# Edge-count windows: new schedule beside the hidden layer, steps of two units for sparse windows, and regrouped mask turns

A Trainium2 kernel in raw Bass, reviewed for correctness before it was run.

## The reference

~~~python
import numpy as np
import jax
import jax.numpy as jnp
def _softmax(x, axis=-1):
    return jax.nn.softmax(x, axis=axis)
def _gelu(x):
    return jax.nn.gelu(x, approximate=True)
def _silu(x):
    return jax.nn.silu(x)
def _sigmoid(x):
    return jax.nn.sigmoid(x)
def _layernorm(x, axis=-1, eps=1e-05):
    m = jnp.mean(x, axis=axis, keepdims=True)
    v = jnp.var(x, axis=axis, keepdims=True)
    return (x - m) / jnp.sqrt(v + eps)
def _scatter_add(tgt, idx, src, axis=0):
    return tgt.at[idx].add(src)
def _segment_sum(src, seg, n):
    return jax.ops.segment_sum(src, seg, n)
kernel_name = 'mk_gps_d1_gnn_r8_af257c'
def setup_inputs(seed: int=0):
    np.random.seed(seed)
    _w = jnp.asarray
    def _rec_inputs():
        import jax
        import jax.numpy as jnp
        _gk = jax.random.key(seed)
        x = -0.0001126 + 1 * jax.random.normal(jax.random.fold_in(_gk, 1), (1250, 768), jnp.float32)
        src = jax.random.randint(jax.random.fold_in(_gk, 2), (20000,), 0, 1250, jnp.int32)
        dst = jnp.minimum((1250 * jax.random.uniform(jax.random.fold_in(_gk, 3), (20000,)) ** 2.0).astype(jnp.int32), 9999)
        _o = jnp.argsort(dst, stable=True)
        src = src[_o]
        dst = dst[_o]
        edge_weight1 = -0.00472126 + 0.997171 * jax.random.normal(jax.random.fold_in(_gk, 13), (20000, 1), jnp.float32)
        return (x, src, dst, edge_weight1)
    x, src, dst, edge_weight1 = _rec_inputs()
    def _L0_gnn_setup():
        import jax, jax.numpy as jnp
        import numpy as np
        N, E, D, H, C = (1250, 12500, 768, 4, 192)
        NEG_SLOPE = 0.2
        def gat_conv(x, src, dst, W, a_src, a_dst, b):
            h = (x @ W).reshape(N, H, C)
            as_n = (h * a_src).sum(-1)
            ad_n = (h * a_dst).sum(-1)
            e = jax.nn.leaky_relu(as_n[src] + ad_n[dst], NEG_SLOPE)
            m = jax.ops.segment_max(e, dst, num_segments=N)
            p = jnp.exp(e - m[dst])
            s = jax.ops.segment_sum(p, dst, num_segments=N)
            alpha = p / (s[dst] + 1e-16)
            out = jax.ops.segment_sum(alpha[:, :, None] * h[src], dst, num_segments=N)
            return out.reshape(N, H * C) + b
        key = jax.random.key(seed)
        ks = jax.random.split(key, 16)
        w = lambda k, shape: jax.random.normal(k, shape, dtype=jnp.float32) * 0.02
        inp = {}
        inp['x'] = jax.random.normal(ks[0], (N, D), dtype=jnp.float32)
        inp['edge_index'] = jax.random.randint(ks[1], (2, E), 0, N, dtype=jnp.int32)
        inp['batch'] = jnp.zeros((N,), dtype=jnp.int32)
        inp['edge_attr'] = jax.random.normal(ks[2], (E, 1), dtype=jnp.float32)
        inp['W_ah'] = w(ks[3], (D, D))
        inp['b_ah'] = jnp.zeros((D,), jnp.float32)
        for i in range(3):
            inp[f'W{i}'] = w(ks[4 + 3 * i], (D, H * C))
            inp[f'a_src{i}'] = w(ks[5 + 3 * i], (H, C))
            inp[f'a_dst{i}'] = w(ks[6 + 3 * i], (H, C))
            inp[f'b{i}'] = jnp.zeros((H * C,), jnp.float32)
        inp['W_out'] = w(ks[13], (3 * D, D))
        inp['b_out'] = jnp.zeros((D,), jnp.float32)
        return inp
    _L0_gnn_all = _L0_gnn_setup()
    _L0_gnn_in = {k: v for k, v in _L0_gnn_all.items() if k in ('W_ah', 'b_ah', 'W0', 'a_src0', 'a_dst0', 'b0', 'W1', 'a_src1', 'a_dst1', 'b1', 'W2', 'a_src2', 'a_dst2', 'b2', 'W_out', 'b_out')}
    del _L0_gnn_all
    def _L0_mix_setup():
        import jax, jax.numpy as jnp
        import numpy as np
        NUM_HEADS = 12
        DIM = 768
        HEAD_DIM = DIM // NUM_HEADS
        key = jax.random.key(seed)
        k1, k2, k3, k4 = jax.random.split(key, 4)
        B, N, C = (4, 1024, DIM)
        x = jax.random.normal(k1, (B, N, C), dtype=jnp.float32)
        W_qkv = jax.random.normal(k2, (3 * C, C), dtype=jnp.float32) * (1.0 / np.sqrt(C))
        W_proj = jax.random.normal(k3, (C, C), dtype=jnp.float32) * (1.0 / np.sqrt(C))
        b_proj = jax.random.normal(k4, (C,), dtype=jnp.float32) * 0.01
        return {'x': x, 'W_qkv': W_qkv, 'W_proj': W_proj, 'b_proj': b_proj}
    _L0_mix_all = _L0_mix_setup()
    _L0_mix_in = {k: v for k, v in _L0_mix_all.items() if k in ('W_qkv', 'W_proj', 'b_proj')}
    del _L0_mix_all
    def _L0_ffn_setup():
        import jax, jax.numpy as jnp
        import numpy as np
        NUM_EXPERTS = 4
        TOPK = 1
        TEMPERATURE = 1.0
        NORM_TOPK_PROB = True
        N_CLS = 1
        N_REL = 4
        key = jax.random.key(seed)
        ks = jax.random.split(key, 7)
        B, N_total, D, r, E = (64, 1029, 768, 64, NUM_EXPERTS)
        x = jax.random.normal(ks[0], (B, N_total, D), dtype=jnp.float32)
        Wd = jax.random.normal(ks[1], (r, D), dtype=jnp.float32) * (1.0 / np.sqrt(D))
        Wg = jax.random.normal(ks[2], (E, r), dtype=jnp.float32) * (1.0 / np.sqrt(r))
        We = jax.random.normal(ks[3], (E, r, r), dtype=jnp.float32) * (1.0 / np.sqrt(r))
        be = jax.random.normal(ks[4], (E, r), dtype=jnp.float32) * 0.01
        Wu = jax.random.normal(ks[5], (D, r), dtype=jnp.float32) * (1.0 / np.sqrt(r))
        gamma = jnp.ones((D,), dtype=jnp.float32)
        return {'x': x, 'Wd': Wd, 'Wg': Wg, 'We': We, 'be': be, 'Wu': Wu, 'gamma': gamma}
    _L0_ffn_all = _L0_ffn_setup()
    _L0_ffn_in = {k: v for k, v in _L0_ffn_all.items() if k in ('Wd', 'Wg', 'We', 'be', 'Wu', 'gamma')}
    del _L0_ffn_all
    return {'x': x, 'src': src, 'dst': dst, 'edge_weight1': edge_weight1, 'L0_gnn_W_ah': _L0_gnn_in['W_ah'], 'L0_gnn_b_ah': _L0_gnn_in['b_ah'], 'L0_gnn_W0': _L0_gnn_in['W0'], 'L0_gnn_a_src0': _L0_gnn_in['a_src0'], 'L0_gnn_a_dst0': _L0_gnn_in['a_dst0'], 'L0_gnn_b0': _L0_gnn_in['b0'], 'L0_gnn_W1': _L0_gnn_in['W1'], 'L0_gnn_a_src1': _L0_gnn_in['a_src1'], 'L0_gnn_a_dst1': _L0_gnn_in['a_dst1'], 'L0_gnn_b1': _L0_gnn_in['b1'], 'L0_gnn_W2': _L0_gnn_in['W2'], 'L0_gnn_a_src2': _L0_gnn_in['a_src2'], 'L0_gnn_a_dst2': _L0_gnn_in['a_dst2'], 'L0_gnn_b2': _L0_gnn_in['b2'], 'L0_gnn_W_out': _L0_gnn_in['W_out'], 'L0_gnn_b_out': _L0_gnn_in['b_out'], 'L0_mix_W_qkv': _L0_mix_in['W_qkv'], 'L0_mix_W_proj': _L0_mix_in['W_proj'], 'L0_mix_b_proj': _L0_mix_in['b_proj'], 'L0_ffn_Wd': _L0_ffn_in['Wd'], 'L0_ffn_Wg': _L0_ffn_in['Wg'], 'L0_ffn_We': _L0_ffn_in['We'], 'L0_ffn_be': _L0_ffn_in['be'], 'L0_ffn_Wu': _L0_ffn_in['Wu'], 'L0_ffn_gamma': _L0_ffn_in['gamma']}
def reference(x, src, dst, edge_weight1, L0_gnn_W_ah, L0_gnn_b_ah, L0_gnn_W0, L0_gnn_a_src0, L0_gnn_a_dst0, L0_gnn_b0, L0_gnn_W1, L0_gnn_a_src1, L0_gnn_a_dst1, L0_gnn_b1, L0_gnn_W2, L0_gnn_a_src2, L0_gnn_a_dst2, L0_gnn_b2, L0_gnn_W_out, L0_gnn_b_out, L0_mix_W_qkv, L0_mix_W_proj, L0_mix_b_proj, L0_ffn_Wd, L0_ffn_Wg, L0_ffn_We, L0_ffn_be, L0_ffn_Wu, L0_ffn_gamma):
    import jax
    import jax.numpy as jnp
    def _L0_gnn_ref(x, edge_index, batch, edge_attr, W_ah, b_ah, W0, a_src0, a_dst0, b0, W1, a_src1, a_dst1, b1, W2, a_src2, a_dst2, b2, W_out, b_out):
        import jax, jax.numpy as jnp
        import numpy as np
        N, E, D, H, C = (1250, 12500, 768, 4, 192)
        NEG_SLOPE = 0.2
        def gat_conv(x, src, dst, W, a_src, a_dst, b):
            h = (x @ W).reshape(N, H, C)
            as_n = (h * a_src).sum(-1)
            ad_n = (h * a_dst).sum(-1)
            e = jax.nn.leaky_relu(as_n[src] + ad_n[dst], NEG_SLOPE)
            m = jax.ops.segment_max(e, dst, num_segments=N)
            p = jnp.exp(e - m[dst])
            s = jax.ops.segment_sum(p, dst, num_segments=N)
            alpha = p / (s[dst] + 1e-16)
            out = jax.ops.segment_sum(alpha[:, :, None] * h[src], dst, num_segments=N)
            return out.reshape(N, H * C) + b
        loops = jnp.arange(N, dtype=edge_index.dtype)
        src = jnp.concatenate([edge_index[0], loops])
        dst = jnp.concatenate([edge_index[1], loops])
        x1 = jax.nn.relu(x @ W_ah + b_ah)
        xs = [jax.nn.relu(gat_conv(x1, src, dst, W, a_s, a_d, b)) for W, a_s, a_d, b in ((W0, a_src0, a_dst0, b0), (W1, a_src1, a_dst1, b1), (W2, a_src2, a_dst2, b2))]
        node_emb = jnp.concatenate(xs, axis=1)
        return jax.nn.relu(node_emb @ W_out + b_out)
    def _L0_mix_ref(x, W_qkv, W_proj, b_proj):
        import jax, jax.numpy as jnp
        import numpy as np
        NUM_HEADS = 12
        DIM = 768
        HEAD_DIM = DIM // NUM_HEADS
        B, N, C = x.shape
        H, D = (NUM_HEADS, HEAD_DIM)
        qkv = x @ W_qkv.T
        qkv = qkv.reshape(B, N, 3, H, D).transpose(2, 0, 3, 1, 4)
        q, k, v = (qkv[0], qkv[1], qkv[2])
        q = jax.nn.elu(q) + 1.0
        k = jax.nn.elu(k) + 1.0
        k_sum = k.sum(axis=-2)
        kv = jnp.einsum('bhnd,bhne->bhde', k, v)
        numerator = jnp.einsum('bhnd,bhde->bhne', q, kv)
        denominator = jnp.einsum('bhnd,bhd->bhn', q, k_sum)
        out = numerator / (denominator[..., None] + 1e-06)
        out = out.transpose(0, 2, 1, 3).reshape(B, N, C)
        out = out @ W_proj.T + b_proj
        return out
    def _L0_ffn_ref(x, Wd, Wg, We, be, Wu, gamma):
        import jax, jax.numpy as jnp
        import numpy as np
        NUM_EXPERTS = 4
        TOPK = 1
        TEMPERATURE = 1.0
        NORM_TOPK_PROB = True
        N_CLS = 1
        N_REL = 4
        h = jax.nn.gelu(jnp.einsum('bnd,rd->bnr', x, Wd), approximate=False)
        cls_tok = h[:, :N_CLS, :]
        rel_tok = h[:, N_CLS:N_CLS + N_REL, :]
        t = h[:, N_CLS + N_REL:, :]
        B, N, r = t.shape
        logits = jnp.einsum('bnr,er->bne', t, Wg) / TEMPERATURE
        scores = jax.nn.softmax(logits, axis=-1)
        topk_w, topk_idx = jax.lax.top_k(scores, TOPK)
        if TOPK > 1 and NORM_TOPK_PROB:
            topk_w = topk_w / jnp.sum(topk_w, axis=-1, keepdims=True)
        expert_all = jnp.einsum('bnr,esr->bnes', t, We) + be
        idx_b = jnp.broadcast_to(topk_idx[..., None], (B, N, TOPK, r))
        sel = jnp.take_along_axis(expert_all, idx_b, axis=2)
        combine = jnp.sum(sel * topk_w[..., None], axis=2)
        full = jnp.concatenate([cls_tok, rel_tok, t + combine], axis=1)
        return jnp.einsum('bnr,dr->bnd', full, Wu) * gamma
    edge_index = jnp.stack([src, dst])
    batch0 = jnp.zeros((1250,), jnp.int32)
    xn = _layernorm(x, axis=-1)
    x = x + _L0_gnn_ref(xn, edge_index, batch0, edge_weight1, L0_gnn_W_ah, L0_gnn_b_ah, L0_gnn_W0, L0_gnn_a_src0, L0_gnn_a_dst0, L0_gnn_b0, L0_gnn_W1, L0_gnn_a_src1, L0_gnn_a_dst1, L0_gnn_b1, L0_gnn_W2, L0_gnn_a_src2, L0_gnn_a_dst2, L0_gnn_b2, L0_gnn_W_out, L0_gnn_b_out) + _L0_mix_ref(xn[None], L0_mix_W_qkv, L0_mix_W_proj, L0_mix_b_proj)[0]
    x = x + _L0_ffn_ref(_layernorm(x, axis=-1)[None], L0_ffn_Wd, L0_ffn_Wg, L0_ffn_We, L0_ffn_be, L0_ffn_Wu, L0_ffn_gamma)[0]
    return x
_drawn_inputs = setup_inputs
def setup_inputs(seed=0):
    import zlib
    import numpy as np
    out = dict(_drawn_inputs(seed))
    spreads = {'L0_gnn_b_ah': (0.0, 0.438),
     'L0_gnn_b0': (0.0, 0.286),
     'L0_gnn_b1': (0.0, 0.295),
     'L0_gnn_b2': (0.0, 0.299),
     'L0_gnn_b_out': (0.0, 0.1),
     'L0_ffn_gamma': (1.0, 0.2)}
    factors = {'L0_gnn_a_src0': 57.777,
     'L0_gnn_a_dst0': 64.0,
     'L0_gnn_a_src1': 64.0,
     'L0_gnn_a_dst1': 64.0,
     'L0_gnn_a_src2': 54.928,
     'L0_gnn_a_dst2': 64.0,
     'L0_mix_b_proj': 3.913,
     'L0_ffn_be': 8.0}
    for name, (base, spread) in spreads.items():
        noise = np.random.default_rng([zlib.crc32(name.encode()), seed]).standard_normal(out[name].shape)
        drawn = base * np.exp(spread * noise) if base else spread * noise
        out[name] = jnp.asarray(drawn.astype(out[name].dtype))
    for name, factor in factors.items():
        out[name] = (out[name] * factor).astype(out[name].dtype)
    return out
~~~

## The kernel before

This version passed the check below.

Parts that the change does not touch are left out, as marked.

~~~python
from contextlib import ExitStack
import concourse.bass as bass
from concourse import mybir
F32 = mybir.dt.float32
F32R = mybir.dt.float32r
BF16 = mybir.dt.bfloat16
FP16 = mybir.dt.float16
I16 = mybir.dt.int16
I32 = mybir.dt.int32
U8 = mybir.dt.uint8
ALU = mybir.AluOpType
ACT = mybir.ActivationFunctionType
AX = mybir.AxisListType
N = 1250
P = 125
NT = N // P
D = 768
KT = D // 128
LAYERS = 3
HL = 4
C = D // HL
HEADS = LAYERS * HL
PAIRS = HEADS // 2
PC = 2 * C
PK = PC // 128
E = 20000
ET = E // P
CE = 4
WD = 50
NW = N // WD
WN = WD * NT
HALF = ET // 2
R = 64
EX = 4
CLS = 5
EPS = 1e-5
SLOPE = 0.2
def whole(n):
    return -(-n // 32) * 32
ROW = 4 * N
X1_AT = whole(2 * NT * N)
MASK_AT = whole(X1_AT + KT * ROW)
XN_AT = whole(MASK_AT + NT * N)
XL_AT = whole(XN_AT + KT * ROW)
STAGE_AT = whole(XL_AT + KT * ROW)
ACC_AT = MASK_AT + 4 * 3008
ARENA = 206720
PROJ = (PAIRS - 1,) + tuple(range(PAIRS - 1))
CH = [(0, 418), (418, 416), (834, 416)]
XCH = [(0, 2 * P), (2 * P, 4 * P), (6 * P, 4 * P)]
DH = 64
# ... lines 52 to 58 left out
def by_rows(engine, out, in_, sem):
    engine.dma_start(out[0:112], in_[0:112]).then_inc(sem, 16)
    engine.dma_start(out[112:P], in_[112:P]).then_inc(sem, 16)
def split_matmul(nc, psum, stationary, moving, first, last):
    (s_high, s_low), (m_high, m_low) = stationary, moving
    nc.tensor.matmul(psum, s_high, m_high, start=first, stop=False)
    nc.tensor.matmul(psum, s_high, m_low, start=False, stop=False)
    return nc.tensor.matmul(psum, s_low, m_high, start=False, stop=last)
def build(nc, x, src_t, dst_t, dst_c, w_ah, b_ah, w_turned, a_block, w_pair, b_gat, w_out, b_out,
          w_qkv, w_proj, b_proj, w_down, w_route, b_exp, w_up, gamma, out):
    def scratch(name, shape):
        return nc.dram_tensor("scratch_" + name, shape, F32, kind="Internal").ap()
# ... lines 71 to 76 left out
    with ctx:
        def sb(name, shape, dt=F32):
            return ctx.enter_context(nc.sbuf_tensor(name, shape, dt))
# ... lines 80 to 95 left out
        amax = sb("amax", [P, HEADS, NT])
        reach_row = sb("reach_row", [1, NW * 2], I32)
        psum = ctx.enter_context(nc.psum_tensor("psum", [128, 8 * 512], F32))
        def bank(b):
# ... lines 100 to 105 left out
        res_out = [ctx.enter_context(nc.semaphore(f"res_out{i}")) for i in range(4)]
        wproj_in = [ctx.enter_context(nc.semaphore(f"wproj_in{i}")) for i in range(2)]
# ... lines 108 to 117 left out
def front(nc, g):
    at, x1T, cnt, mask, xnh, xnl, ab, acol, ncol = (g[k] for k in "at x1T cnt mask xnh xnl ab acol ncol".split())
    ident, ones, bank = (g[k] for k in "ident ones bank".split())
    with ExitStack() as ctx:
        def sb(name, shape, dt=F32):
            return ctx.enter_context(nc.sbuf_tensor(name, shape, dt))
        def sem(name):
            return ctx.enter_context(nc.semaphore(name))
        S = STAGE_AT
# ... lines 127 to 130 left out
        chunk_f = at("chunk_f", MASK_AT + 2048, [HALF, 2 * P])
        node_i = at("node_i", X1_AT, [P, WN], I32)
        has = [at(f"has{m}", o, [P, NT, 5 * WD], BF16) for m, o in enumerate((S + 18432, S + 23456, MASK_AT))]
        WS = S + 30720
        w_high = [at(f"wah_high{o}", WS + 3072 * o, [128, KT, 128], F32R) for o in range(KT)]
# ... lines 136 to 138 left out
        Z = WS + 3072 * 2 * KT
        src_i, dst_i = at("src_i", Z, [P, ET], I32), at("dst_i", Z + 640, [P, ET], I32)
        src_f, dst_f = at("src_f", Z + 1280, [P, ET + 2 * CE]), at("dst_f", Z + 1952, [P, ET + 2 * CE])
        tile_f = at("tile_f", Z, [P, ET + 2 * CE])
        hot_part = [at(f"hot_part{q}", Z + 512 * q, [P, 2, 128], BF16) for q in range(CE // 2)]
        hot_pair = [at(f"hot_pair{e}", Z + o, [P, WN], BF16) for e, o in enumerate((1024, 8192, 9216, 10240))]
        first_pair = [[at(f"first_pair{e}", whole(X1_AT + ROW * e + 3000), [P, WN], BF16) for e in range(CE)],
                      [at(f"later_pair{e}", S + 1024 * e, [P, WN], BF16) for e in range(CE)]]
        first_part = [[at(f"first_part{q}", whole(X1_AT + ROW * (CE + q) + 3000), [P, 2, 128], BF16) for q in range(CE // 2)],
                      [at(f"later_part{q}", S + 1024 * CE + 512 * q, [P, 2, 128], BF16) for q in range(CE // 2)]]
        wa = at("wa", Z + 2624, [128, KT, 2 * HEADS])
        place = at("place", Z + 3200, [P, WN], FP16)
        part_h, pair_f = at("part_h", Z + 4224, [P, ET + 2 * CE], FP16), at("pair_f", Z + 4896, [P, ET + 2 * CE])
        eye_part = at("eye_part", Z + 5568, [P, 3 * P + 1], BF16)
        eye_pair = at("eye_pair", Z + 6336, [P, 512], BF16)
# ... lines 154 to 157 left out
        minus_low = sb("minus_low", [HEADS, 1])
        start_i, start = sb("start_i", [NW, 1], I32), sb("start", [NW, 2])
        unit_no_i, unit_no = at("unit_no_i", MASK_AT + 1024, [NW, ET], I32), at("unit_no", MASK_AT + 3072, [NW, ET])
        lowest_in, highest_in = at("lowest_in", MASK_AT + 11264, [NW, ET]), at("highest_in", MASK_AT + 4096, [NW, ET])
        in_reach = at("in_reach", MASK_AT + 1024, [NW, ET])
        reach_f, reach = sb("reach_f", [NW, 2]), sb("reach", [NW, 2], I32)
        stats = sb("stats", [P, 2, 2, 6])
        moments = sb("moments", [P, NT, 2])
        rstd, std, eps, shift = sb("rstd", [P, NT]), sb("std", [P, NT]), sb("eps", [P, 1]), sb("shift", [P, NT])
        root = sb("root", [P, 1])
        x_in = [sem(f"x_in{i}") for i in range(6)]
        raw_in = [sem(f"raw_in{i}") for i in range(3)]
        (edges_in, shift_ready, low_ready, xl_ready, a_low, bias_in, reach_in, wq_in, wq_ready, wT_in, blk_in, waT_full, waT_ready, wa_full, wa_ready) = (
            sem(s) for s in "edges_in shift_ready low_ready xl_ready a_low bias_in reach_in wq_in wq_ready wT_in blk_in waT_full waT_ready wa_full wa_ready".split())
        const_ready, reach_ready, scores_out = (sem(s) for s in "const_ready reach_ready scores_out".split())
        xn_ready, xt_full, xt_free, x1_full, x1_free = (sem(s) for s in "xn_ready xt_full xt_free x1_full x1_free".split())
        ab_full, at_full, at_ready = (sem(s) for s in "ab_full at_full at_ready".split())
        first_ready, first_free, hot_ready, hot_free, ct_full, ct_ready, turn_full, turn_free, dve_own, pool_own = (
            sem(s) for s in "first_ready first_free hot_ready hot_free ct_full ct_ready turn_full turn_free dve_own pool_own".split())
        eps_ready, ends_ready, ends_in, ab_taken = sem("eps_ready"), sem("ends_ready"), sem("ends_in"), sem("ab_taken")
        var_ready, std_ready = sem("var_ready"), sem("std_ready")
        block = ctx.enter_context(nc.Block())
        X1 = tuple((c, o) for c in range(len(XCH)) for o in range(KT))
        XL = (4, 12, 2 * NT)
        LAYER_AT, TURNED_AT = {7: 0, 9: 1, 11: 2}, {8: 0, 10: 1, 12: 2}
        BESIDE = {8 + j: {3: 2 * j, KT: 2 * j + 1} for j in range(5)}
        BESIDE.update({13 + j: {2: 10 + 3 * j, 4: 11 + 3 * j, KT: 12 + 3 * j} for j in range(4)})
        BESIDE[17] = {3: 22, KT: 23}
        TAKEN = 8
        WINDOWS = tuple(range(NW - 1, -1, -1))
        MASKED_AT = {10: 0, 11: 1, 12: 2, 13: 3, 15: 4, 16: 5, 18: 6, 21: 7, 23: 8, 24: 9}
        LOADS = (0, 13)
        def reaches(n, engine):
            first, last = (WINDOWS[12], WINDOWS[0]) if n == 0 else (0, WINDOWS[13])
            _, ends_of = nc.values_load_multi_w_load_instructions(
                g["reach_row"][0:1, 2 * first:2 * last + 2], engines=(engine,), min_val=0, max_val=ET,
                skip_runtime_bounds_check_because="VectorE has bound both ends of each reach to the units there are")
            return {w: ends_of[2 * (w - first):2 * (w - first) + 2] for w in range(first, last + 1)}
        SCORED, HAS = 9, (1, 0, 2, 1, 0)
        LOW_AT = NW - 1
        TURNS = ((2, 0, 4), (3, 4, 4), (7, 8, 2))
        @block.sync
        def _(sp):
            def x_rows(t):
                if t >= 6:
                    sp.wait_ge(x_in[t % 6], 32)
                by_rows(sp, xN[:, t, :], g["x"][t * P:(t + 1) * P, :], x_in[t % 6])
            def hidden_weights(o):
                sp.dma_start(w_raw[o][:, :, :], g["w_ah"][o]).then_inc(raw_in[o % 3], 16)
            def turned_half(q):
                sp.dma_start(wT[q if q < 4 else q - 2][:, :, :], g["w_turned"][q // 2, q % 2]).then_inc(wT_in, 16)
            x_rows(0)
            x_rows(1)
            x_rows(2)
            hidden_weights(0)
            x_rows(3)
            hidden_weights(1)
# ... lines 215 to 232 left out
            for k, row in enumerate((lowest_in, highest_in)):
                sp.dma_start(row[:, :], g["dram_ends"][k].partition_broadcast(NW)).then_inc(ends_in, 16)
            sp.wait_ge(xt_full, 12)
            sp.wait_ge(wT_in, 32)
# ... lines 237 to 252 left out
        def _(pool):
            own = Counter(pool, pool_own)
            nc.gpsimd.iota(node_i[:, :], pattern=[[1, WN]], base=0, channel_multiplier=0).then_inc(const_ready, 1)
            nc.gpsimd.iota(start_i[:, :], pattern=[[0, 1]], base=0, channel_multiplier=WD).then_inc(const_ready, 1)
            nc.gpsimd.iota(unit_no_i[:, :], pattern=[[1, ET]], base=0, channel_multiplier=0).then_inc(const_ready, 1)
            own.done(nc.gpsimd.memset(ident[:, :], 0.0))
# ... lines 259 to 277 left out
        def _(dve):
# ... lines 279 to 293 left out
            for t in range(NT):
# ... lines 295 to 303 left out
                if t == 1:
                    dve.wait_ge(const_ready, 7)
                    own.done(nc.vector.tensor_copy(place[:, :], node_i[:, :]))
                if t == 6:
                    dve.wait_ge(edges_in, 48)
                    own.done(nc.vector.tensor_copy(chunk_f[:, :], chunk_i[:, :]))
                    own.done(nc.vector.tensor_copy(src_f[:, 0:ET], src_i[:, :]))
                    own.done(nc.vector.tensor_copy(dst_f[:, 0:ET], dst_i[:, :]))
                    own.done(nc.vector.memset(src_f[:, ET:ET + 2 * CE], 0.0))
                    own.done(nc.vector.memset(dst_f[:, ET:ET + 2 * CE], -1.0))
                    units_of = chunk_f[:, :].rearrange("c (u p) -> c u p", u=2)
                    own.done(nc.vector.tensor_reduce(ends[:, 0, :], units_of, axis=AX.X, op=ALU.min))
                    nc.vector.tensor_reduce(ends[:, 1, :], units_of, axis=AX.X, op=ALU.max).then_inc(ends_ready, 1)
                if t == 7:
                    own.done(nc.vector.tensor_scalar(tile_f[:, :], src_f[:, :], float(P), None, ALU.is_ge))
                    for j in range(2, NT):
                        own.done(nc.vector.scalar_tensor_tensor(tile_f[:, :], src_f[:, :], float(P * j), tile_f[:, :],
                                                                op0=ALU.is_ge, op1=ALU.add))
                    own.done(nc.vector.scalar_tensor_tensor(part_h[:, :], tile_f[:, :], -float(P), src_f[:, :], op0=ALU.mult, op1=ALU.add))
                    own.done(nc.vector.scalar_tensor_tensor(pair_f[:, :], dst_f[:, :], float(NT), tile_f[:, :], op0=ALU.mult, op1=ALU.add))
            for i in range(2 * NT - 4, 2 * NT):
                low_part(i)
            own.done(nc.vector.tensor_copy(start[:, 0:1], start_i[:, :]))
            own.done(nc.vector.tensor_scalar(start[:, 1:2], start[:, 0:1], float(WD), None, ALU.add))
            own.done(nc.vector.tensor_copy(unit_no[:, :], unit_no_i[:, :]))
            dve.wait_ge(ends_in, 48)
            own.done(nc.vector.tensor_scalar(in_reach[:, :], lowest_in[:, :], start[:, 1:2], None, ALU.is_lt))
            own.done(nc.vector.scalar_tensor_tensor(in_reach[:, :], highest_in[:, :], start[:, 0:1], in_reach[:, :],
                                                    op0=ALU.is_ge, op1=ALU.mult))
            far = float(2 * ET)
            own.done(nc.vector.tensor_scalar(in_reach[:, :], in_reach[:, :], -1.0, -far, ALU.add, ALU.mult))
            own.done(nc.vector.tensor_tensor(lowest_in[:, :], unit_no[:, :], in_reach[:, :], ALU.add))
            own.done(nc.vector.tensor_tensor(highest_in[:, :], unit_no[:, :], in_reach[:, :], ALU.subtract))
            own.done(nc.vector.tensor_reduce(reach_f[:, 0:1], lowest_in[:, :], axis=AX.X, op=ALU.min))
            own.done(nc.vector.tensor_reduce(reach_f[:, 1:2], highest_in[:, :], axis=AX.X, op=ALU.max))
            own.done(nc.vector.tensor_scalar(reach_f[:, 0:1], reach_f[:, 0:1], float(ET - 1), None, ALU.min))
            own.done(nc.vector.tensor_scalar(reach_f[:, 1:2], reach_f[:, 1:2], 0.0, 1.0, ALU.max, ALU.add))
            nc.vector.tensor_copy(reach[:, :], reach_f[:, :]).then_inc(reach_ready, 1)
            dve.wait_ge(reach_in, 16)
            dve.sem_inc(hot_free, CE)
            units = dve.alloc_register("dve_units")
            dve.reg_mov(units, 0)
            for n, w in enumerate(WINDOWS):
                if n in LOADS:
                    bounds = reaches(n, mybir.EngineType.DVE)
                pairs, parts = first_pair[n >= TAKEN], first_part[n >= TAKEN]
                for e in range(CE):
                    if e % 2 == 0:
                        if n:
                            dve.wait_ge(first_free, CE * (n - 1) + e + 2)
                        nc.vector.tensor_tensor(parts[e // 2][:, :, 0:P], place[:, 0:P].unsqueeze(1).to_broadcast([P, 2, P]),
                                                part_h[:, bass.ds(bounds[w][0] + e, 2)].unsqueeze(2).to_broadcast([P, 2, P]), ALU.is_equal)
                    nc.vector.tensor_scalar(pairs[e][:, :], place[:, :], float(WN * w), pair_f[:, bass.ds(bounds[w][0] + e, 1)],
                                            ALU.add, ALU.is_equal).then_inc(first_ready, 1)
                if n == LOW_AT:
                    dve.wait_ge(at_ready, len(CH))
                    own.done(nc.vector.tensor_reduce(low[:, :], abT[0:HEADS, :], axis=AX.X, op=ALU.min))
                    nc.vector.tensor_scalar(minus_low[:, :], low[:, :], -1.0, None, ALU.mult).then_inc(a_low, 1)
                with dve.Fori(bounds[w][0] + CE, bounds[w][1], CE) as unit:
                    for e in range(CE):
                        if e % 2 == 0:
                            dve.reg_add(units, units, 2)
                            dve.wait_ge(hot_free, dve.snap(units))
                            nc.vector.tensor_tensor(hot_part[e // 2][:, :, 0:P], place[:, 0:P].unsqueeze(1).to_broadcast([P, 2, P]),
                                                    part_h[:, bass.ds(unit + e, 2)].unsqueeze(2).to_broadcast([P, 2, P]), ALU.is_equal)
                        nc.vector.tensor_scalar(hot_pair[e][:, :], place[:, :], float(WN * w), pair_f[:, bass.ds(unit + e, 1)],
                                                ALU.add, ALU.is_equal).then_inc(hot_ready, 1)
            dve.wait_ge(wq_ready, 1)
            nc.vector.tensor_tensor(g["wq_low"][:, :, :], g["wq_raw"][:, :, :], g["wq_high"][:, :, :].bitcast(F32),
                                    ALU.subtract).then_inc(wq_ready, 1)
        @block.scalar
        def _(act):
            def deviation(t):
                act.wait_ge(var_ready, t + 1)
                nc.scalar.activation(std[:, t:t + 1], moments[:, t, 1:2], ACT.Sqrt, bias=eps[:, :]).then_inc(std_ready, 1)
            def normalise(t):
                act.wait_ge(shift_ready, t + 1)
                nc.scalar.activation(xN[:, t, :], xN[:, t, :], ACT.Identity, scale=rstd[:, t:t + 1], bias=shift[:, t:t + 1])\
                    .then_inc(xn_ready, 1)
            def take_x(t):
                for i in (2 * t, 2 * t + 1):
                    act.wait_ge(xt_full, i + 1)
                    nc.scalar.activation(xnh[:, 3 * (i % 2):3 * (i % 2) + 3, t * P:(t + 1) * P],
                                         bank(i % 4)[:, 0:3 * P].rearrange("p (k n) -> p k n", k=3), ACT.Copy)\
# ... lines 388 to 404 left out
                if t >= 4:
                    take_x1(t - 4)
            def take_score_weights(layer):
                act.wait_ge(waT_full, layer + 1)
                for half in range(2):
                    nc.scalar.activation(waT[:, 384 * half:384 * (half + 1)], bank(2 + half)[32 * half:32 * half + 2 * HL, 0:384], ACT.Copy)\
                        .then_inc(waT_ready, 1)
            def take_turned_weights(layer):
                act.wait_ge(wa_full, layer + 1)
                nc.scalar.activation(wa[:, :, :].rearrange("p k (s h) -> p k s h", s=2)[:, :, :, layer * HL:(layer + 1) * HL],
                                     bank(7)[:, 0:KT * 2 * HL].rearrange("p (k s h) -> p k s h", k=KT, s=2), ACT.Copy)\
                    .then_inc(wa_ready, 1)
            def take_window(n):
                w = WINDOWS[n]
                here = bank(n % 2)[0:P, 0:WN].rearrange("p (d t) -> p t d", t=NT)
                act.wait_ge(ct_full, n + 1)
                nc.scalar.activation(cnt[:, :, WD * w:WD * (w + 1)], here, ACT.Copy).then_inc(ct_ready, 1)
                nc.scalar.activation(has[HAS[w // 5]][:, :, WD * (w % 5):WD * (w % 5 + 1)], here, ACT.Sign).then_inc(ct_ready, 1)
                if n in MASKED_AT:
                    take_mask(MASKED_AT[n])
            def take_mask(m):
                t = NT - 1 - m
                for k, (at_bank, t0, n) in enumerate(TURNS):
                    act.wait_ge(turn_full, len(TURNS) * m + k + 1)
                    nc.scalar.activation(mask[:, t, t0 * P:(t0 + n) * P], bank(at_bank)[0:P, 0:P * n], ACT.Copy).then_inc(turn_free, 1)
            def take_scores():
                for i, (c0, n) in enumerate(CH):
                    act.wait_ge(at_full, i + 1)
                    nc.scalar.activation(abT[:, c0:c0 + n], bank(4 + i)[32 * i:32 * i + 2 * HEADS, 0:n], ACT.Copy).then_inc(at_ready, 1)
            def take_columns():
                act.wait_ge(ab_full, 1)
                nc.scalar.activation(ab[:, :, :], bank(7)[0:P, 0:NT * 2 * HEADS].rearrange("p (t h) -> p t h", t=NT), ACT.Copy)\
                    .then_inc(ab_taken, 1)
            take_x(NT - 1)
            for i in range(NT - 4, len(X1)):
                for k in range(1, KT):
                    if k in BESIDE.get(i, {}):
                        take_window(BESIDE[i][k])
                take_x1(i)
                if i in LAYER_AT:
# ... lines 445 to 447 left out
                if i == len(X1) - 1:
                    take_scores()
                if i in BESIDE:
                    take_window(BESIDE[i][KT])
            take_columns()
            act.wait_ge(a_low, 1)
            nc.scalar.activation(abT[0:HEADS, :], abT[0:HEADS, :], ACT.Identity, bias=minus_low[:, :]).then_inc(a_low, 1)
            act.wait_ge(wq_in, 16)
            nc.scalar.activation(g["wq_high"][:, :, :], g["wq_raw"][:, :, :], ACT.Copy).then_inc(wq_ready, 1)
            take_window(NW - 1)
        @block.tensor
        def _(pe):
# ... lines 460 to 469 left out
            def hidden(i):
# ... lines 471 to 478 left out
                for k in range(KT):
                    if k in BESIDE.get(i, {}):
                        window(BESIDE[i][k])
                    last = split_matmul(nc, bank(4 + i % 3)[:, 0:n], (w_high[o][:, k, :], w_low[o][:, k, :]),
                                        (xnh[:, k, c0:c0 + n], xnl[:, k, c0:c0 + n]), k == 0, k == KT - 1)
                last.then_inc(x1_full, 1)
            def score_weights(layer):
                pe.wait_ge(wT_in, 32 * (layer + 1))
                if layer == 0:
                    pe.wait_ge(blk_in, 16)
                    pe.wait_ge(xl_ready, 2 * NT)
                else:
                    pe.wait_ge(waT_ready, 2 * layer)
                for c in range(KT):
                    for half in range(2):
                        q = 2 * layer + half
                        last = nc.tensor.matmul(bank(2 + half)[32 * half:32 * half + 2 * HL, 0:384], a_blk[:, layer, c, :],
                                                wT[q if q < 4 else q - 2][:, c, :], start=c == 0, stop=c == KT - 1)
                last.then_inc(waT_full, 1)
            def turn_score_weights(layer):
# ... lines 499 to 506 left out
            pe.reg_mov(units, 0)
            bounds = {}
            def window(n):
                w = WINDOWS[n]
                if n == 0:
                    pe.wait_ge(reach_in, 16)
                if n in LOADS:
                    bounds.update(reaches(n, mybir.EngineType.PE))
                if n:
                    pe.wait_ge(ct_ready, 2 * (n - 1))
                here, (t, r) = bank(n % 2)[0:P, 0:WN], divmod(WD * w, P)
                nc.tensor.matmul(here, eye_part[:, P - r:2 * P - r], eye_pair[:, NT - 1 - t:NT - 1 - t + WN], start=True,
                                 stop=False, skip_group_check=True)
                if r + WD > P:
                    nc.tensor.matmul(here, eye_part[:, 2 * P - r:3 * P - r], eye_pair[:, NT - 2 - t:NT - 2 - t + WN], start=False,
                                     stop=False, skip_group_check=True)
                pairs, parts = first_pair[n >= TAKEN], first_part[n >= TAKEN]
                for e in range(CE):
                    pe.wait_ge(first_ready, CE * n + e + 1)
                    nc.tensor.matmul(here, parts[e // 2][:, e % 2, 0:P], pairs[e][:, :], start=False, stop=False,
                                     skip_group_check=True).then_inc(first_free, 1)
                with pe.Fori(bounds[w][0] + CE, bounds[w][1], CE):
                    for e in range(CE):
                        pe.reg_add(units, units, 1)
                        pe.wait_ge(hot_ready, pe.snap(units))
                        nc.tensor.matmul(here, hot_part[e // 2][:, e % 2, 0:P], hot_pair[e][:, :], start=False, stop=False,
                                         skip_group_check=True).then_inc(hot_free, 1)
                nc.tensor.matmul(bank(n % 2)[0:P, 0:1], eye_part[:, 0:P], eye_pair[:, 0:1], start=False, stop=True,
                                 skip_group_check=True).then_inc(ct_full, 1)
                if n in MASKED_AT:
                    turn_mask(MASKED_AT[n])
            def turn_mask(m):
                t = NT - 1 - m
                pe.wait_ge(ct_ready, 2 * -(-P * (m + 1) // WD))
                for k, (at_bank, t0, n) in enumerate(TURNS):
                    if m:
                        pe.wait_ge(turn_free, len(TURNS) * (m - 1) + k + 1)
                    elif k < 2:
                        pe.wait_ge(waT_ready, 2 * LAYERS)
                    else:
                        pe.wait_ge(wa_ready, LAYERS)
                    if m == SCORED and k == 2:
                        pe.wait_ge(ab_taken, 1)
                    for j in range(n):
                        last = nc.tensor.matmul(bank(at_bank)[0:P, P * j:P * (j + 1)],
                                                has[HAS[t // 2]][:, t0 + j, P * (t % 2):P * (t % 2 + 1)], eye[:, 0:P],
                                                start=True, stop=True)
                    last.then_inc(turn_full, 1)
            def scores():
                pe.wait_ge(x1_free, len(X1))
                pe.wait_ge(wa_ready, LAYERS)
                for k in range(KT):
# ... lines 559 to 563 left out
            def turn_scores():
                pe.wait_ge(at_ready, len(CH))
                pe.wait_ge(turn_free, SCORED * len(TURNS))
                for t in range(NT):
                    last = nc.tensor.transpose(bank(7)[0:P, t * 2 * HEADS:(t + 1) * 2 * HEADS], abT[:, t * P:(t + 1) * P],
# ... lines 569 to 573 left out
            for i in range(len(X1)):
# ... lines 575 to 581 left out
                if i == len(X1) - 1:
                    scores()
                if i in BESIDE:
                    window(BESIDE[i][KT])
            turn_scores()
            window(NW - 1)
def attention(nc, g):
    at, xnh, xnl, mask, amax, bank = (g[k] for k in "at xnh xnl mask amax bank".split())
    ident = g["ident"]
    with ExitStack() as ctx:
        def sb(name, shape, dt=F32):
            return ctx.enter_context(nc.sbuf_tensor(name, shape, dt))
        def sem(name):
            return ctx.enter_context(nc.semaphore(name))
        w_raw, w_high, w_low = g["wq_raw"], g["wq_high"], g["wq_low"]
        S = STAGE_AT
# ... lines 598 to 615 left out
        KG = NT // 2
        QC = len(CH)
        YG = ((0, 3), (3, 3), (6, 3), (9, 1))
        NG = len(YG)
        def num_bank(i, j):
            return 6 if i < PAIRS - 1 else (6, 0, 1, 2)[j]
        def turn_bank(i, j):
            return 7 if i < PAIRS - 1 else (7, 3, 4, 5)[j]
        @block.sync
        def _(sp):
            def a_row(head):
                if head >= 2:
                    sp.wait_ge(head_max, NT * (head - 1))
                sp.dma_start(arow[head % 2][:, :], g["dram_a"][head:head + 1, :].to_broadcast([128, N])).then_inc(arow_in[head % 2], 16)
            def weights(i):
                if i >= 2:
# ... lines 632 to 664 left out
        def _(dve):
# ... lines 666 to 676 left out
            def k_features(i, gr):
                dve.wait_ge(k_exp, KG * i + gr + 1)
                here = kf[:, 2 * gr:2 * gr + 2, :]
                nc.vector.scalar_tensor_tensor(here, ke[:, (KG * i + gr) % 2, :, :], 1.0, here, op0=ALU.min, op1=ALU.max)\
                    .then_inc(k_ready, 1)
# ... lines 682 to 695 left out
            def reciprocals(i, j):
# ... lines 697 to 702 left out
                recs.done(nc.vector.tensor_scalar(here, sums, 1e-6, None, ALU.add))
                nc.vector.reciprocal(here, here).then_inc(rec_ready, 1)
            dve.wait_ge(zeroed, 5)
            for i in range(PAIRS):
# ... lines 707 to 726 left out
        def _(act):
# ... lines 728 to 731 left out
            def take_kv(i, gr):
                G = KG * i + gr
# ... lines 734 to 788 left out
        def _(pe):
            def keys(i, gr):
                G = KG * i + gr
# ... lines 792 to 862 left out
def projection(nc, g):
    at, bank, ab, amax, ident, x1T = (g[k] for k in "at bank ab amax ident x1T".split())
    with ExitStack() as ctx:
        def sb(name, shape, dt=F32):
            return ctx.enter_context(nc.sbuf_tensor(name, shape, dt))
        def sem(name):
            return ctx.enter_context(nc.semaphore(name))
        yh = at("yh", XN_AT, [128, KT, N], F32R)
        yl = at("yl", XL_AT, [128, KT, N], F32R)
        S = STAGE_AT
# ... lines 873 to 890 left out
        EARLY = 6
        UVB = ((6, 0, 4), (7, 4, 4), (6, 8, 2))
# ... lines 893 to 920 left out
        def _(act):
            for k in range(KT):
                act.wait_ge(w_in[k % 2], 16 * (k // 2 + 1 + (k % 2)))
                nc.scalar.activation(wh[:, k, :], w_raw[k % 2][:, :], ACT.Copy).then_inc(wh_ready, 1)
                if k >= 2:
                    act.wait_ge(y_in[(k + 1) % 3], 16 * (2 if k == KT - 1 else 1))
                nc.scalar.activation(yh[:, k, :], y_tile[k][:, :], ACT.Copy).then_inc(yh_ready, 1)
            act.wait_ge(yl_ready, 1)
# ... lines 929 to 978 left out
        def _(pe):
            def part(i, k, first, last):
                t, c = i // 2, slice(384 * (i % 2), 384 * (i % 2 + 1))
                nodes = slice(t * P, (t + 1) * P)
                return split_matmul(nc, bank(i % 8)[0:P, 0:384], (yh[:, k, nodes], yl[:, k, nodes]),
                                    (wh[:, k, c], wl[k][:, c]), first, last)
            def turn_factors():
                pe.wait_ge(uv_ready, 1)
                for b, (at_bank, t0, n) in enumerate(UVB):
# ... lines 988 to 991 left out
                    last.then_inc(uvt_full, 1)
            def first_parts(stationary, moving, first):
                for i in range(EARLY):
                    c, nodes = slice(384 * (i % 2), 384 * (i % 2 + 1)), slice(P * (i // 2), P * (i // 2 + 1))
# ... lines 996 to 1019 left out
def convolutions(nc, g):
    at, acc, x1T, cnt, acol, ncol, ident, bank, psum = (
        g[k] for k in "at acc x1T cnt acol ncol ident bank psum".split())
    with ExitStack() as ctx:
        def sb(name, shape, dt=F32):
            return ctx.enter_context(nc.sbuf_tensor(name, shape, dt))
        def sem(name):
            return ctx.enter_context(nc.semaphore(name))
        RING = 4
# ... lines 1029 to 1031 left out
        S = ACC_AT + 4 * NT * D
# ... lines 1033 to 1050 left out
        W = EX + EX * R
        GROUPS = ((0, 3), (3, 3), (6, 4))
        DOWNS = ((0, 3), (3, 2), (5, 1), (6, 3), (9, 1))
        UB = (3, 4, 7)
        CB = (4, 5, 0)
        RB = (3, 4, 3, 3, 2, 3, 6, 5, 6, 5)
# ... lines 1057 to 1084 left out
        TILES = 2 * NT
        ALL = PAIRS * TILES
        AHEAD, EARLIER = 3, NT + 3
        PERIODS = range(-1, PAIRS)
# ... lines 1089 to 1093 left out
        def _(sp):
# ... lines 1095 to 1100 left out
            def biases(i):
                if i:
                    sp.wait_ge(g_ready, TILES * i)
                sp.dma_start(b_pair[:, :], g["b_gat"][i:i + 1, :].to_broadcast([128, PC])).then_inc(bias_in, 16)
            def pair_weights(i):
                sp.wait_ge(h_full, NT * i)
# ... lines 1107 to 1111 left out
            def adapter_weights():
                sp.wait_ge(h_full, NT * PAIRS)
                sp.dma_start(wd, g["w_down"]).then_inc(w_in, 16)
                sp.dma_start(wr[0:R, :], g["w_route"]).then_inc(w_in, 16)
                sp.dma_start(wr[R:R + 1, EX:W], g["b_exp"].unsqueeze(0)).then_inc(w_in, 16)
                sp.dma_start(wu, g["w_up"]).then_inc(w_in, 16)
                sp.dma_start(gam, g["gamma"].partition_broadcast(128)).then_inc(w_in, 16)
# ... lines 1119 to 1155 left out
        def _(dve):
# ... lines 1157 to 1192 left out
            def accumulate(i, t, halves=(0, 1)):
                if i == 0 and t == 0:
                    dve.wait_ge(acc_in, 32)
                for half in halves:
                    dve.wait_ge(o_full, TILES * i + 2 * t + half + 1)
                    here = acc[:, t, 384 * half:384 * (half + 1)]
                    nc.vector.tensor_tensor(here, here, bank(6 + half)[0:P, 0:384], ALU.add).then_inc(o_free, 1)
            def pair_weights_low(i):
                dve.wait_ge(wph_ready, i)
# ... lines 1202 to 1245 left out
            def combine(b):
# ... lines 1247 to 1259 left out
                nc.vector.tensor_tensor(comb[:, ts, :, :], these[:, :, 0:1, :].to_broadcast([P, n, 2, R]),
                                        these[:, :, 1:2, :].to_broadcast([P, n, 2, R]), ALU.add).then_inc(comb_ready, 1)
            def add_choice(b):
                t0, n = GROUPS[b]
                here = full[:, t0 * P:(t0 + n) * P]
                dve.wait_ge(f_ready, 2 * (down_of(t0 + n - 1) + 1))
                dve.wait_ge(c_full, b + 1)
                nc.vector.tensor_tensor(here, here, bank(CB[b])[:, 0:n * P], ALU.add).then_inc(full_ready, 1)
            def full_low(b):
                t0, n = GROUPS[b]
                c = slice(t0 * P, (t0 + n) * P)
                dve.wait_ge(full_ready, 3 * b + 2)
                nc.vector.tensor_tensor(fh[R:2 * R, c], full[R:2 * R, c], fh[R:2 * R, c].bitcast(F32), ALU.subtract)\
                    .then_inc(full_ready, 1)
            def add_up(first, last):
                for u in range(first, last):
                    dve.wait_ge(up_full, u + 1)
                    here = acc[:, u // 2, 384 * (u % 2):384 * (u % 2 + 1)]
                    nc.vector.tensor_tensor(here, here, bank(UB[u % 3])[0:P, 0:384], ALU.add).then_inc(y_ready, 1)
            def residual_stored():
                for i in range(4):
# ... lines 1281 to 1359 left out
        def _(act):
# ... lines 1361 to 1405 left out
            def gelu(d):
# ... lines 1407 to 1410 left out
                nc.scalar.activation(full[:, c], bank(2)[:, 0:n * P], ACT.Gelu).then_inc(f_ready, 1)
            def take_routes(first, last):
                for t in range(first, last):
                    act.wait_ge(r_full, t + 1)
# ... lines 1415 to 1484 left out
        def _(pe):
# ... lines 1486 to 1528 left out
            def outputs(i, t):
                if t == 0:
                    pe.wait_ge(wol_ready, i + 1 if i + 1 < PAIRS else i + PK)
                    if i + 1 < PAIRS:
                        pe.wait_ge(h_ready, NT * (i + 2) - 1)
# ... lines 1534 to 1551 left out
            def down(d):
# ... lines 1553 to 1563 left out
                last.then_inc(d_full, 1)
            def routes(first, last):
                for t in range(first, last):
                    if t == 0:
                        pe.wait_ge(one_ready, 2)
                    pe.wait_ge(f_ready, 2 * down_of(t) + 1 if t != 4 else 6)
                    if t == 6:
                        pe.wait_ge(o_free, TILES * PAIRS - 1)
# ... lines 1572 to 1577 left out
            def turn_choice(b):
# ... lines 1579 to 1587 left out
                last.then_inc(c_full, 1)
            def up(first, last):
                for u in range(first, last):
                    if u in [2 * t0 for t0, _ in GROUPS]:
# ... lines 1592 to 1601 left out
                    nc.tensor.matmul(here, both, wuh[:, c], start=True, stop=False)
                    nc.tensor.matmul(here, both, wul[:, c], start=False, stop=True).then_inc(up_full, 1)
            for i in PERIODS:
                if i in (0, 1):
# ... lines 1606 to 1646 left out
def kernel(**inputs):
# ... lines 1648 to 1683 left out
    for name, v in data.items():
        arrays[f"in_{name}"] = np.ascontiguousarray(v)
        args.append(nc.dram_tensor(f"in_{name}", v.shape, mybir.dt.from_np(v.dtype), kind="ExternalInput").ap())
    args.append(nc.dram_tensor("out_0", (N, D), F32, kind="ExternalOutput").ap())
# ... lines 1688 to 1691 left out
~~~

## The change

The change packs more of the 25 count windows beside earlier hidden-layer steps, so that DVE's one-hot building overlaps more of PE's matmul work. Sparse windows loop over two units per trip instead of four, so a short reach pays for fewer units outside it. From window 17 on, the dense windows return to four units with both pairs of one-hot slots. Mask turns are regrouped to follow the new order, and window 0 is counted before windows 2 and 1.

~~~diff
--- before.py
+++ after.py
@@ -179,22 +179,21 @@
         block = ctx.enter_context(nc.Block())
         X1 = tuple((c, o) for c in range(len(XCH)) for o in range(KT))
         XL = (4, 12, 2 * NT)
         LAYER_AT, TURNED_AT = {7: 0, 9: 1, 11: 2}, {8: 0, 10: 1, 12: 2}
-        BESIDE = {8 + j: {3: 2 * j, KT: 2 * j + 1} for j in range(5)}
-        BESIDE.update({13 + j: {2: 10 + 3 * j, 4: 11 + 3 * j, KT: 12 + 3 * j} for j in range(4)})
-        BESIDE[17] = {3: 22, KT: 23}
-        TAKEN = 8
-        WINDOWS = tuple(range(NW - 1, -1, -1))
-        MASKED_AT = {10: 0, 11: 1, 12: 2, 13: 3, 15: 4, 16: 5, 18: 6, 21: 7, 23: 8, 24: 9}
+        BESIDE = {8 + j: {2: 3 * j, 4: 3 * j + 1, KT: 3 * j + 2} for j in range(6)}
+        BESIDE.update({14: {KT: 18}, 15: {3: 19, KT: 20}, 16: {KT: 21}, 17: {3: 22, KT: 23}})
+        TAKEN, DENSE = 12, 17
+        WINDOWS = tuple(range(NW - 1, 2, -1)) + (0, 2, 1)
+        MASKED_AT = {14: (0, 1), 16: (2,), 17: (3,), 18: (4,), 19: (5,), 20: (6,), 21: (7,), 24: (8, 9)}
         LOADS = (0, 13)
         def reaches(n, engine):
-            first, last = (WINDOWS[12], WINDOWS[0]) if n == 0 else (0, WINDOWS[13])
+            first, last = (NW - 13, NW - 1) if n == 0 else (0, NW - 14)
             _, ends_of = nc.values_load_multi_w_load_instructions(
                 g["reach_row"][0:1, 2 * first:2 * last + 2], engines=(engine,), min_val=0, max_val=ET,
                 skip_runtime_bounds_check_because="VectorE has bound both ends of each reach to the units there are")
             return {w: ends_of[2 * (w - first):2 * (w - first) + 2] for w in range(first, last + 1)}
-        SCORED, HAS = 9, (1, 0, 2, 1, 0)
+        SCORED, HAS = 8, (1, 0, 2, 1, 0)
         LOW_AT = NW - 1
         TURNS = ((2, 0, 4), (3, 4, 4), (7, 8, 2))
         @block.sync
         def _(sp):
@@ -339,9 +338,9 @@
             own.done(nc.vector.tensor_scalar(reach_f[:, 0:1], reach_f[:, 0:1], float(ET - 1), None, ALU.min))
             own.done(nc.vector.tensor_scalar(reach_f[:, 1:2], reach_f[:, 1:2], 0.0, 1.0, ALU.max, ALU.add))
             nc.vector.tensor_copy(reach[:, :], reach_f[:, :]).then_inc(reach_ready, 1)
             dve.wait_ge(reach_in, 16)
-            dve.sem_inc(hot_free, CE)
+            dve.sem_inc(hot_free, 2)
             units = dve.alloc_register("dve_units")
             dve.reg_mov(units, 0)
             for n, w in enumerate(WINDOWS):
                 if n in LOADS:
@@ -358,16 +357,20 @@
                 if n == LOW_AT:
                     dve.wait_ge(at_ready, len(CH))
                     own.done(nc.vector.tensor_reduce(low[:, :], abT[0:HEADS, :], axis=AX.X, op=ALU.min))
                     nc.vector.tensor_scalar(minus_low[:, :], low[:, :], -1.0, None, ALU.mult).then_inc(a_low, 1)
-                with dve.Fori(bounds[w][0] + CE, bounds[w][1], CE) as unit:
-                    for e in range(CE):
+                if n == DENSE:
+                    dve.sem_inc(hot_free, CE - 2)
+                step = CE if n >= DENSE else 2
+                with dve.Fori(bounds[w][0] + CE, bounds[w][1], step) as unit:
+                    for e in range(step):
+                        slot = (e + step - 2) % CE
                         if e % 2 == 0:
                             dve.reg_add(units, units, 2)
                             dve.wait_ge(hot_free, dve.snap(units))
-                            nc.vector.tensor_tensor(hot_part[e // 2][:, :, 0:P], place[:, 0:P].unsqueeze(1).to_broadcast([P, 2, P]),
+                            nc.vector.tensor_tensor(hot_part[slot // 2][:, :, 0:P], place[:, 0:P].unsqueeze(1).to_broadcast([P, 2, P]),
                                                     part_h[:, bass.ds(unit + e, 2)].unsqueeze(2).to_broadcast([P, 2, P]), ALU.is_equal)
-                        nc.vector.tensor_scalar(hot_pair[e][:, :], place[:, :], float(WN * w), pair_f[:, bass.ds(unit + e, 1)],
+                        nc.vector.tensor_scalar(hot_pair[slot][:, :], place[:, :], float(WN * w), pair_f[:, bass.ds(unit + e, 1)],
                                                 ALU.add, ALU.is_equal).then_inc(hot_ready, 1)
             dve.wait_ge(wq_ready, 1)
             nc.vector.tensor_tensor(g["wq_low"][:, :, :], g["wq_raw"][:, :, :], g["wq_high"][:, :, :].bitcast(F32),
                                     ALU.subtract).then_inc(wq_ready, 1)
@@ -419,10 +422,10 @@
                 here = bank(n % 2)[0:P, 0:WN].rearrange("p (d t) -> p t d", t=NT)
                 act.wait_ge(ct_full, n + 1)
                 nc.scalar.activation(cnt[:, :, WD * w:WD * (w + 1)], here, ACT.Copy).then_inc(ct_ready, 1)
                 nc.scalar.activation(has[HAS[w // 5]][:, :, WD * (w % 5):WD * (w % 5 + 1)], here, ACT.Sign).then_inc(ct_ready, 1)
-                if n in MASKED_AT:
-                    take_mask(MASKED_AT[n])
+                for m in MASKED_AT.get(n, ()):
+                    take_mask(m)
             def take_mask(m):
                 t = NT - 1 - m
                 for k, (at_bank, t0, n) in enumerate(TURNS):
                     act.wait_ge(turn_full, len(TURNS) * m + k + 1)
@@ -524,21 +527,23 @@
                 for e in range(CE):
                     pe.wait_ge(first_ready, CE * n + e + 1)
                     nc.tensor.matmul(here, parts[e // 2][:, e % 2, 0:P], pairs[e][:, :], start=False, stop=False,
                                      skip_group_check=True).then_inc(first_free, 1)
-                with pe.Fori(bounds[w][0] + CE, bounds[w][1], CE):
-                    for e in range(CE):
+                step = CE if n >= DENSE else 2
+                with pe.Fori(bounds[w][0] + CE, bounds[w][1], step):
+                    for e in range(step):
+                        slot = (e + step - 2) % CE
                         pe.reg_add(units, units, 1)
                         pe.wait_ge(hot_ready, pe.snap(units))
-                        nc.tensor.matmul(here, hot_part[e // 2][:, e % 2, 0:P], hot_pair[e][:, :], start=False, stop=False,
+                        nc.tensor.matmul(here, hot_part[slot // 2][:, slot % 2, 0:P], hot_pair[slot][:, :], start=False, stop=False,
                                          skip_group_check=True).then_inc(hot_free, 1)
                 nc.tensor.matmul(bank(n % 2)[0:P, 0:1], eye_part[:, 0:P], eye_pair[:, 0:1], start=False, stop=True,
                                  skip_group_check=True).then_inc(ct_full, 1)
-                if n in MASKED_AT:
-                    turn_mask(MASKED_AT[n])
+                for m in MASKED_AT.get(n, ()):
+                    turn_mask(m)
             def turn_mask(m):
                 t = NT - 1 - m
-                pe.wait_ge(ct_ready, 2 * -(-P * (m + 1) // WD))
+                pe.wait_ge(ct_ready, 2 * (NW if m >= NT - 2 else -(-P * (m + 1) // WD)))
                 for k, (at_bank, t0, n) in enumerate(TURNS):
                     if m:
                         pe.wait_ge(turn_free, len(TURNS) * (m - 1) + k + 1)
                     elif k < 2:
~~~

## The check

The check is the build for the chip, then a run in the instruction-level simulator with its race detector on. The run must end, and the outputs must be finite and agree with the reference within bounds. The ways it can end:

A. it passes
B. a data race: two accesses to the same memory (SBUF, PSUM or DRAM) that nothing orders, a PSUM bank conflict among them
C. a semaphore race: a wait that different increments can meet, or an increment or clear that is not ordered with a wait and can change what the wait sees
D. deadlock or hang: instructions wait on each other for ever, whether the build finds the cycle, the simulator stops, or the run times out
E. NaN or inf turns up in an output or on the way
F. wrong values: finite, but they differ from the reference by more than the check allows
G. a read of memory that was never written or still holds another tile's data, or an access out of bounds
H. the build refuses the kernel: no space, an operand or instruction that the hardware rules do not allow, or a check of the builder such as low-precision accumulation
I. the chip stops the program with an error

## The review, before the run

**Schedule.** `BESIDE` covers windows 0 to 23 once each: 0–17 at i=8..13, 18 at 14, 19–20 at 15, 21 at 16, 22–23 at 17. Window 24 follows `turn_scores()`. PE and ACT walk the same order. PE's `ct_ready` wait of `2 * (n - 1)` asks only for window n-2, so no cycle appears.

**Reaches.** The loads cover w=12..24 at n=0 and w=0..11 at n=13. `WINDOWS[13:]` is 11..3, 0, 2, 1, so every key is loaded. The largest index is inside the `ET + 2 * CE` padding. Extra units match no edge of the window.

**First pairs.** With `TAKEN = 12`, windows 0–11 use the space in `x1T` past column 750. Window 11 precedes hidden(12), and `take_x1(12)` follows PE's reads through `x1_full`. The later buffers are first written after `first_free` reaches 46, inside window 11. That is the same place, `BESIDE[11][KT]`, as old window 7.

**`has` buffers.**
- `has[0]` is rewritten at n=15, after ACT took masks 0 and 1 at n=14.
- `has[1]` is rewritten at n=20, after mask 3 at n=17.
- `has[2]` shares bytes with mask tiles 0–3, first written at mask 6 (n=20), after mask 5 at n=19.
- `has[2]` is now first written at n=10 during i=11, earlier than before. The visible tenants of that space finish before `reach_ready`; four allocation lines are not shown.

**Mask turns.** Masks 0–7 need at most 20 windows, all in descending order. Masks 8 and 9 wait for `2 * NW` = 50, which `take_window(24)` supplies first. Banks 2, 3 and 7 are free at n=14, because the last turned weights are at i=12 and the `waT_ready` and `wa_ready` waits remain. `SCORED = 8` matches: `turn_scores` waits for 24 increments of `turn_free`, and mask 8 waits for `ab_taken` before bank 7.

**Hot slots, as data.** Sparse trips use slots 0 and 1. With 2 credits and U' units used, the wait for U'+2 needs U' frees, so reuse is strict. Dense trips use slots 2, 3, 0, 1. Let U be the units used before window 17. The first dense wait, U+2, opens unused slots 2 and 3. The second, U+4, needs all U frees before slots 0 and 1 are rewritten. PE's `slot` formula agrees, and both engines take the same trips. The values should be right.

**Hot slots, as a semaphore.** This deserves the least trust. `hot_free` is raised by PE's matmuls and now also, in mid-stream, by `dve.sem_inc(hot_free, CE - 2)`. The old single `sem_inc(hot_free, CE)` came before every PE increment, since PE needs `hot_ready` first. The new second one has no such order.

Before it, DVE's last wait on `hot_free` proves only U-2 frees. Its `first_free` wait at n=17 reaches 68, which is the last opening matmul of window 16, issued before that window's loop. Window 16 is w=8, nodes 400–449. It holds about 20000·(0.600−0.566) ≈ 690 edges, so it spans 6 or 7 units and its loop runs one or two trips. PE's increments U-1 and U are therefore unordered with DVE's second credit.

The wait for U+2 can be reached as 2+U, by PE's last two frees, or as 4+(U−2), by the new credit. Window 17 (w=7, about 730 edges) does enter its loop, so this wait executes. It is harmless to data, since DVE's own credit precedes its wait. A detector that asks which increments meet a wait can still refuse it. One that discounts increments already ordered before the waiter would accept it. A wait for all U frees before the second credit would remove the doubt.

**Numerics, shapes, build.** Dtypes, matmul shapes, loop forms and the number of bounds loaded are unchanged.

Chances: A 40, B 5, C 46, D 3, E 0.5, F 2, G 1.5, H 1.5, I 0.5.

Forecast: C.

## The result

The version passed the check. It also gave the right result on a Trainium2 chip.

## Why

The run passed and the chip agreed. Counting the changed semaphores and buffers shows why. The variants with a slip named below were not run.

**The second credit on `hot_free`.** Let U be the units built in loops before window 17. DVE has given 2 credits, so its last sparse wait, for U, proves U-2 frees by PE. At `DENSE`, `dve.sem_inc(hot_free, CE - 2)` raises DVE's own share to 4. The next wait, for U+2, stands after it in the same DVE queue, so both credits are always in when it is tested. It therefore means U-2 PE frees and nothing else. PE's frees come from one engine in order, so each count names one set of them. The credit and PE's last two increments are unordered, but that changes no meaning.

**The slots.** Sparse trips use slots 0 and 1, and the wait for U'+2 with 2 credits needs all U' frees. Dense trips use `slot = (e + step - 2) % CE`, so 2, 3, 0, 1.
- The first dense wait proves U-2 frees, and slots 2 and 3 have never been read by the loops.
- The second wait, U+4, proves all U frees before slots 0 and 1 are rewritten.
- In later dense trips each wait proves the frees of the previous trip's same slots.

Without the rotation, slots 0 and 1 would be rewritten with only U-2 frees proven, while PE might still read units U-1 and U. Rotating on DVE alone would make PE read the wrong slots. Giving all four credits at the start would break the sparse trips.

**`SCORED`.** On PE, `turn_scores()` stands before `window(NW - 1)`, and mask 8 is now turned inside that window. `turn_scores` waits for `SCORED * len(TURNS)`, which is 24 increments from masks 0 to 7. Had `SCORED` stayed 9, PE would wait for 27. The missing three follow mask 8's matmuls, which stand later on PE: a deadlock.

**Masks 8 and 9.** The last three windows are now 0, 2, 1. Mask 8 covers nodes 125 to 249, so it needs window 2, at n=23. The old expression gives 23 windows, a wait of 46, which does not include the evacuation of n=23. `NW if m >= NT - 2` makes the wait 50, so every Sign write into `has` comes first.

**Reuse of `has`.** ACT writes these buffers and also takes the masks after `turn_full`, so its own order protects the rewrites. `has[0]` is rewritten at n=15, after masks 0 and 1 at n=14. `has[1]` is rewritten at n=20, after mask 3 at n=17. Mask 6 writes over `has[2]` at n=20, after mask 5 at n=19.

**`TAKEN`.** Windows 0 to 11 end beside i=11, before hidden step 12 starts on the last chunk of `x1T`. So `TAKEN = 12` moves the opening pairs out of that space at the same step as before. A value such as 15 would put window 14's pairs there with nothing to order them against the writing of step 12's result, as far as the printed lines show.

**Reaches.** The new bounds in `reaches` equal the old ones, 12 to 24 and 0 to 11, and every window finds its pair.

**Not settled.** The rule by which the detector judged `hot_free` is not shown. It accepted the pattern, and the count above explains why it could. The full list of tenants in the staging space is not settled by the printed lines either.

## On a chip

A chip run here also gave the right result, but that run samples only some interleavings of PE's last frees with DVE's second credit. That the others are safe rests on the code, namely the order of the credit and the wait in DVE's queue and the slot rotation.

## The review in hindsight

The forecast was C and was wrong. The step that failed is "The wait for U+2 can be reached as 2+U, by PE's last two frees, or as 4+(U−2), by the new credit." The first case cannot occur at that wait: `dve.sem_inc(hot_free, CE - 2)` stands before `dve.wait_ge(hot_free, dve.snap(units))` in the same queue, so the value tested always contains all four of DVE's credits.

The review had this fact in hand, in "since DVE's own credit precedes its wait", and even wrote that a detector which discounts such increments would accept it. It then leaned to the stricter detector without support and gave C 46 against A 40. Subtracting the waiter's own credits before asking which increments remain would have left one ordered source, PE.

The rest of its counting was sound: the slot rotation, `SCORED = 8`, the wait of 50 for masks 8 and 9, and the reuse of `has`.

## What to carry to other kernels

When a waiting engine raises its own semaphore in mid-stream with a `sem_inc`, subtract the credits that precede the wait in its queue, then ask who can supply the rest. If one engine supplies them all in order of completion, each count names one set of its instructions; check that set against the slots that the wait opens. When the number of slots in use grows, check that the first wait after the new credit opens only slots that were idle. When work moves past a fixed point in an engine's order, recompute every wait count that stands at or before that point.
